# A change to a kernel

A Trainium2 kernel in raw Bass. Each change is traced through the code before it is run; then its result is given, and at the end why.

## The inputs

From the reference program:

~~~python
kernel_name = 'mk_flamingo_gated_d4_seqx_r8_c490f4'
~~~

The reference program's inputs, by name, type and shape:

~~~text
x: float32 [4, 256, 128]
ctx_1024: float32 [4, 256, 128]
g_xattn: float32 [4]
g_ffn: float32 [4]
L0_xattn_Wq: float32 [128, 128]
L0_xattn_bq: float32 [128]
L0_xattn_Wk: float32 [128, 128]
L0_xattn_bk: float32 [128]
L0_xattn_Wv: float32 [128, 128]
L0_xattn_bv: float32 [128]
L0_xattn_Wo: float32 [128, 128]
L0_xattn_bo: float32 [128]
L0_ffn_gate_w: float32 [8, 128]
L0_ffn_we_gate: float32 [8, 128, 128]
L0_ffn_we_up: float32 [8, 128, 128]
L0_ffn_we_down: float32 [8, 128, 128]
L0_ffn_ws_gate: float32 [256, 128]
L0_ffn_ws_up: float32 [256, 128]
L0_ffn_ws_down: float32 [128, 256]
L1_xattn_ptb_gamma: float32 [128]
L1_xattn_W_fused: float32 [128, 2176]
L1_xattn_W_attn_out: float32 [1024, 128]
L1_xattn_W_ff_out: float32 [512, 128]
L1_xattn_ca_gamma: float32 [128]
L1_xattn_ca_ctx_gamma: float32 [128]
L1_xattn_W_q: float32 [128, 1024]
L1_xattn_W_kv: float32 [128, 128]
L1_xattn_W_out: float32 [1024, 128]
L1_ffn_gate_w: float32 [16, 128]
L1_ffn_w1: float32 [16, 128, 512]
L1_ffn_w2: float32 [16, 512, 128]
L2_xattn_Wq: float32 [128, 128]
L2_xattn_bq: float32 [128]
L2_xattn_Wk: float32 [128, 128]
L2_xattn_bk: float32 [128]
L2_xattn_Wv: float32 [128, 128]
L2_xattn_bv: float32 [128]
L2_ffn_gate_w: float32 [8, 128]
L2_ffn_expert_bias: float32 [8]
L2_ffn_w_up: float32 [8, 176, 128]
L2_ffn_w_down: float32 [8, 128, 176]
L2_ffn_shared_w_up: float32 [176, 128]
L2_ffn_shared_w_down: float32 [128, 176]
L3_xattn_Wq: float32 [128, 128]
L3_xattn_bq: float32 [128]
L3_xattn_Wk: float32 [128, 128]
L3_xattn_bk: float32 [128]
L3_xattn_Wv: float32 [128, 128]
L3_xattn_bv: float32 [128]
L3_xattn_Wo: float32 [128, 128]
L3_xattn_bo: float32 [128]
L3_xattn_rel_key_table: float32 [257, 8]
L3_xattn_rel_value_table: float32 [257, 8]
L3_ffn_ln1_w: float32 [128]
L3_ffn_ln2_w: float32 [128]
L3_ffn_wqkv: float32 [192, 128]
L3_ffn_wo: float32 [128, 128]
L3_ffn_gate_w: float32 [8, 128]
L3_ffn_w13: float32 [8, 512, 128]
L3_ffn_w2: float32 [8, 128, 256]
~~~

## The kernel

This version passes the check below. Parts that the changes do not touch are left out, as marked.

~~~python
from contextlib import ExitStack
import numpy as np
import concourse.bass as bass
from concourse import mybir
F32 = mybir.dt.float32
BF16 = mybir.dt.bfloat16
U32 = mybir.dt.uint32
ALU = mybir.AluOpType
ACT = mybir.ActivationFunctionType
X = mybir.AxisListType.X
B, S, D = 4, 256, 128
N = B * S
P = 128
NT = N // P
HALF = 512
H = 16
HD = D // H
DH = 64
E0, E1, E2, E3 = 8, 16, 8, 8
CAP0, CAP1 = 320, 80
FF1 = 512
HID2 = 176
HID2B = HID2 - P
REL = 128
EPS = 1e-5
SLOTS = E1 * CAP1
UNITS = 8
NEG = -3.0e38
STAGES = 8
def half(i):
    return slice(HALF * i, HALF * (i + 1))
def tile(t):
    return slice(P * t, P * (t + 1))
class Counted:
    def __init__(self, sem, past):
        self.sem, self.past = sem, past
def until(eng, counted, n):
    eng.wait_ge(counted.sem, n + counted.past)
class Attention:
    def __init__(self, sems, totals, width, causal, iters, units, staged_by, projected_by):
        self.width, self.causal, self.iters, self.units = width, causal, iters, units
# ... lines 42 to 48 left out
        self.staged = counted("staged", staged_by)
# ... lines 50 to 64 left out
    def qt(self, u):
        return u // 4 % 2
    def key_tiles(self, u):
        return 1 if self.causal and self.qt(u) == 0 else 2
    def count(self, c, u):
        return sum(1 for v in range(u) if c < self.key_tiles(v))
    def ends_group(self, u):
        return u >= 0 and (u + 1) % self.per_group == 0
def wait_count(eng, sem, per, it, n):
    if isinstance(it, int):
        if per * it + n > 0:
# ... lines 76 to 82 stand in the diff
            return ctx.enter_context(nc.sbuf_tensor(name, shape, dt))
        def sem(name):
            return ctx.enter_context(nc.semaphore(name))
        ps = ctx.enter_context(nc.psum_tensor("ps", [P, 8, HALF], F32))
        xT = sb("xT", [P, N])
        ctxT = sb("ctxT", [P, N])
        hT = sb("hT", [P, N])
        h1T = sb("h1T", [P, N])
        sq = sb("sq", [P, N])
        xc = sb("xc", [P, N])
        ident = sb("ident", [P, P])
        identb = sb("identb", [P, P], BF16)
# ... lines 95 to 98 left out
        zerob = sb("zerob", [P, HALF], BF16)
        causalb = sb("causalb", [P, P], BF16)
        cols = sb("cols", [P, 32])
        hmask = sb("hmask", [P, 4])
# ... lines 103 to 106 left out
        iota_e = sb("iota_e", [P, E1])
        slot_of = sb("slot_of", [P, E1])
# ... lines 109 to 111 left out
        w0 = sb("w0", [P, 9, D])
# ... lines 113 to 115 left out
        gw = sb("gw", [P, E0 + E1 + E2 + E3])
# ... lines 117 to 119 left out
        w1 = sb("w1", [P, 8 * D + D + DH + 8 * D + 8 * D + D + DH + 8 * D])
        up2 = sb("up2", [P, E2, HID2], BF16)
        dn2 = sb("dn2", [P, E2, 2, D], BF16)
        arena = sb("arena", [P, 2 * E1 * FF1])
        q_all = sb("q_all", [P, N])
        k_all = sb("k_all", [P, N])
        q_st = sb("q_st", [P, 8, S])
        km = sb("km", [P, 4, S])
# ... lines 128 to 134 left out
        before, causal = onorm[:, 0:P], onorm[:, P:2 * P]
# ... lines 136 to 149 left out
        a_sb = prob[:, 1, :, :].rearrange("p j k -> p (j k)").rearrange("p (i n) -> p i n", i=2)
        c_sb = probT[:, 0, :, :]
        d_sb = probT[:, 1, :, :]
        ld = {k: sem("ld_" + k) for k in ("c", "x", "w0", "m0", "w1", "e1", "w2", "f2", "w3", "m3", "r3", "out")}
# ... lines 154 to 157 left out
        x_done = sem("x_done")
# ... lines 159 to 188 left out
        def link(eng, ins):
            links[0] += 1
            ins.then_inc(chain, 1)
            eng.wait_ge(chain, links[0])
        def norm_pe(pe, k, km_, src, wait_src):
            for i in range(2):
                if km_ is not None:
                    wait_src(pe, i)
                    nc.tensor.matmul(ps[:, i, :], meaner[:, :], src[:, half(i)], start=True, stop=True).then_inc(n_mean, 1)
# ... lines 198 to 207 left out
        def norm_dve(v, k, km_, src, dst, gamma):
            if k:
                v.wait_ge(n_out, 2 * k)
            for i in range(2):
                if km_ is not None:
                    v.wait_ge(n_mean, 2 * km_ + i + 1)
                    nc.vector.tensor_tensor(xc[:, half(i)], src[:, half(i)], ps[:, i, :], ALU.subtract).then_inc(n_cent, 1)
# ... lines 215 to 217 left out
            for i in range(2):
                v.wait_ge(n_wide, 2 * k + i + 1)
                if gamma is None:
                    nc.vector.tensor_tensor(dst[:, half(i)], cen[:, half(i)], ps[:, 2 + i, :], ALU.mult).then_inc(n_out, 1)
                else:
                    nc.vector.scalar_tensor_tensor(dst[:, half(i)], cen[:, half(i)], gamma, ps[:, 2 + i, :],
                                                   ALU.mult, ALU.mult).then_inc(n_out, 1)
        def norm_act(act, k, km_, src, wait_src):
            for i in range(2):
                if km_ is not None:
                    act.wait_ge(n_cent, 2 * km_ + i + 1)
                    nc.scalar.activation(sq[:, half(i)], xc[:, half(i)], ACT.Square).then_inc(n_sq, 1)
                else:
                    wait_src(act, i)
                    nc.scalar.activation(sq[:, half(i)], src[:, half(i)], ACT.Square).then_inc(n_sq, 1)
            act.wait_ge(n_var, k + 1)
            nc.scalar.activation(std[:, :], ps[:, 2, 0:NT], ACT.Sqrt, bias=eps[:, 0:1]).then_inc(n_std, 1)
        def x_ready(k):
            def wait(eng, i):
                if k == 0:
                    eng.wait_ge(ld["x"], 32)
                    eng.wait_ge(ld["c"], 16 * len(loads["c"]))
                    eng.wait_ge(made, 1)
                else:
                    eng.wait_ge(x_done, 2 * (k - 1) + i + 1)
            return wait
        def norm_ready(k):
            def wait(eng, i):
                eng.wait_ge(n_out, 2 * k + i + 1)
# ... lines 247 to 249 left out
        def scores(pe, A, it, u):
            wait_count(pe, A.exped, A.units, it, max(0, u - 1))
            banks = [ps[:, sc_bank(u, 2 * jp), :].rearrange("p (j k) -> p j k", j=2) for jp in range(2)]
            A.score(it, u, banks, A.key_tiles(u) * P).then_inc(A.scored.sem, 1)
        def turn(pe, A, it, u):
            until(pe, A.exped, it * A.units + u + 1)
            for c in range(A.key_tiles(u)):
                wait_count(pe, A.moved[c], A.count(c, A.units), it, A.count(c, u))
                for j in range(4):
                    last = nc.tensor.transpose(ps[:, 4 + c, tile(j)], prob[:, u % 2, j, tile(c)], ident[:, :])
                last.then_inc(A.turned[c].sem, 1)
        def weigh(pe, A, it, u):
# ... lines 262 to 265 left out
            if A.width == HD:
                if u % 4 == 0:
                    until(pe, A.normed, it * A.groups + g)
                for j in range(4):
                    for c in range(last_c + 1):
                        last = nc.tensor.matmul(ps[32 * j:32 * j + HD, 6, tile(u % 4)], A.value(it, u, c, j),
                                                A.probT(it, u, c, j), start=(c == 0), stop=(c == last_c),
                                                skip_group_check=True)
            else:
                until(pe, A.normed, it * A.groups + max(0, g - 1))
                for c in range(last_c + 1):
                    for p in range(2):
                        last = nc.tensor.matmul(ps[DH * p:DH * p + DH, 6 + u % 2, 0:S], A.value(it, u, c, p),
                                                probT[:, u % 2, c, S * p:S * p + S], start=(c == 0), stop=(c == last_c),
                                                skip_group_check=True)
            last.then_inc(A.weighed.sem, 1)
        def spread(pe, A, it, g):
            until(pe, A.widened, it * A.groups + g + 1)
            if A.width == HD:
                until(pe, A.stored, it * A.groups + g)
                for i in range(4):
                    last = nc.tensor.matmul(ps[:, 7, tile(i)], A.inverse(g)[:, tile(i)], ident[:, :], start=True, stop=True)
            else:
                for i in range(2):
                    last = nc.tensor.matmul(ps[:, 6 + g % 2, S + P * i:S + P * i + P], A.inverse(g)[:, tile(i)], ident[:, :],
                                            start=True, stop=True, skip_group_check=True)
            last.then_inc(A.spread.sem, 1)
        def out_project(pe, A, it, g):
            until(pe, A.normed, it * A.groups + g + 1)
            for i in range(4):
                last = nc.tensor.matmul(ps[:, 7, 0:P], A.wo(i), onorm[:, tile(i)], start=(i == 0), stop=(i == 3))
            last.then_inc(A.outed.sem, 1)
# ... lines 298 to 382 left out
        def attn_act(act, A):
            def exps(it, u):
# ... lines 385 to 389 left out
                for j in range(4):
                    s = ps[:, sc_bank(u, j), :].rearrange("p (j k) -> p j k", j=2)[:, j % 2, 0:n]
                    h = at + A.head(j)
                    last = nc.scalar.activation(prob[:, u % 2, j, 0:n], s, ACT.Exp, bias=negmax[:, u % 2, j:j + 1],
                                                accum_out=sums[:, g % 4, h:h + 1])
                last.then_inc(A.exped.sem, 1)
            def widen(it, g):
                until(act, A.inverted, it * A.groups + g + 1)
                wait_count(act, A.spread, A.groups, it, max(0, g - 1))
                nh, w = (H, 32) if A.width == HD else (4, DH)
                nc.scalar.copy(A.inverse(g).rearrange("p (h w) -> p h w", w=w),
                               rsum[:, g % 4, 0:nh].unsqueeze(2).broadcast_to([P, nh, w])).then_inc(A.widened.sem, 1)
            def spread_move(it, g):
                until(act, A.spread, it * A.groups + g + 1)
                wait_count(act, A.normed, A.groups, it, max(0, g - 1))
                src, n = (ps[:, 7, :], HALF) if A.width == HD else (ps[:, 6 + g % 2, S:2 * S], S)
                nc.scalar.copy(rspread[:, g % 2, 0:n], src).then_inc(A.spread_sb.sem, 1)
            def store(it, g):
                until(act, A.outed, it * A.groups + g + 1)
                nc.scalar.copy(A.output(it, g), ps[:, 7, 0:P]).then_inc(A.stored.sem, 1)
            def iteration(it, following):
                for u in range(A.units + 4):
# ... lines 412 to 418 left out
                    if following is not None and u == A.units:
                        A.stage_act(act, following)
                    if A.width == HD and A.ends_group(u - 4):
                        store(it, (u - 4) // A.per_group)
            if A.loop:
                batches(act, A, lambda: A.stage_act(act, 0), iteration)
# ... lines 425 to 431 left out
        attn_sems = {x: sem(f"attn_{x}") for x in ("staged", "projected", "scored", "maxed", "exped", "turned0", "turned1",
# ... lines 433 to 435 left out
        def attention(width, causal, iters, units, staged_by, projected_by, loop):
            A = Attention(attn_sems, attn_totals, width, causal, iters, units, staged_by, projected_by)
            A.loop = loop
            A.inverse = lambda g: km[:, 2 * (g % 2):2 * (g % 2) + 2, :].rearrange("p a s -> p (a s)")
            A.head = lambda j: j
            A.project = A.stage = A.stage_act = A.stage_values = nothing
            A.before_pe = A.after_pe = A.before_dve = A.after_dve = A.before_act = A.after_act = nothing
            A.probT = lambda it, u, c, j: probT[:, u % 2, c, tile(j)]
# ... lines 444 to 473 stand in the diff
            h = 4 * (u % 4) + j
            return v_st[:, c, h * HD:(h + 1) * HD]
# ... lines 476 to 482 stand in the diff
        v0d, t0 = sem("L0_v_done"), sem("L0_t")
        def rope_pe(pe, wt, first, other, wait_h, done, qk_from_h):
            for w in range(4):
                src = hT if w < 2 or qk_from_h else other
                for i in range(2):
                    if w == 0:
                        wait_h(pe, i)
                    nc.tensor.matmul(ps[:, 2 * w + i, :], wt[:, w, :], src[:, half(i)], start=True, stop=True).then_inc(done, 1)
        def rope_dve(v, done, rdy, biases, t):
            for i in range(2):
                for w, dst in ((0, q_all), (2, k_all)):
                    cs = 2 - w
                    v.wait_ge(done, 2 * (w + 1) + i + 1)
                    pair = (a_sb, g_sb) if w == 0 else (c_sb, d_sb)
                    for r, tmp in enumerate(pair):
                        nc.vector.scalar_tensor_tensor(
                            tmp[:, i, :].rearrange("p (b s) -> p b s", b=2),
                            ps[:, 2 * (w + r) + i, :].rearrange("p (b s) -> p b s", b=2),
                            biases[w + r], rope[:, cs + r, :].unsqueeze(1).broadcast_to([P, 2, S]),
                            ALU.add, ALU.mult).then_inc(t, 1)
                    v.wait_ge(t, 4 * i + 2 * (w // 2) + 2)
                    nc.vector.tensor_tensor(dst[:, half(i)], pair[0][:, i, :], pair[1][:, i, :], ALU.add).then_inc(rdy, 1)
        def l0_attn_pe(pe):
            norm_pe(pe, 0, 0, xT, x_ready(0))
            pe.wait_ge(ld["w0"], 16)
            rope_pe(pe, w0, 0, ctxT, norm_ready(0), q0, False)
            pe.wait_ge(k0, 4)
            for t in range(NT):
                mm = nc.tensor.matmul(ps[:, t // 4, tile(t % 4)], ctxT[:, tile(t)], w0[:, 4, :], start=True, stop=True)
            mm.then_inc(v0, 1)
            attn_pe(pe, A0)
        def values_dve(v, layer, done, vd, heads, width):
            v.wait_ge(done, 1)
            n = heads * width
            for i in range(2):
                o = v_all[:, 4 * i:4 * i + 4, 0:n]
                src = ps[:, i, :].rearrange("p (t n) -> p t n", t=4)[:, :, 0:n]
                if layer is None:
                    nc.vector.tensor_copy(o, src).then_inc(vd, 1)
                else:
                    nc.vector.tensor_tensor(o, src, bv[:, layer:layer + 1, 0:n].broadcast_to([P, 4, n]), ALU.add).then_inc(vd, 1)
        def residual(v, k, i, y, gate, bias, tmp):
# ... lines 525 to 527 left out
            nc.vector.scalar_tensor_tensor(xT[:, half(i)], y, gates[:, gate:gate + 1], xT[:, half(i)],
                                           ALU.mult, ALU.add).then_inc(x_done, 1)
        def l0_attn_dve(v):
            v.wait_ge(ld["c"], 16 * len(loads["c"]))
            v.sem_inc(attn_sems["normed"], 1)
            nc.vector.memset(eps[:, :], EPS)
            nc.vector.memset(zerob[:, :], 0.0)
            nc.vector.memset(ones[:, :], 1.0)
            nc.vector.memset(onesb[:, :], 1.0)
            nc.vector.tensor_copy(identb[:, :], ident[:, :])
            nc.vector.tensor_copy(beforeb[:, :], before[:, :])
            nc.vector.tensor_copy(causalb[:, :], causal[:, :]).then_inc(made, 1)
# ... lines 540 to 545 stand in the diff
            attn_dve(v, A0)
            v.wait_ge(gated, 1)
            for i in range(2):
                until(v, A0.stored, 2 * B)
                residual(v, 0, i, att[:, half(i)], 0, col(C_BO0), a_sb[:, i, :])
        def l0_attn_act(act):
            act.wait_ge(ld["c"], 16 * len(loads["c"]))
            act.sem_inc(attn_sems["stored"], 1)
# ... lines 554 to 560 stand in the diff
        def logits_pe(pe, k, first, e, done):
            for t in range(NT):
                pe.wait_ge(n_out, 2 * k + t // 4 + 1)
                mm = nc.tensor.matmul(ps[:, 4, t * e:(t + 1) * e], hT[:, tile(t)], gw[:, first:first + e], start=True, stop=True)
            mm.then_inc(done, 1)
        def softmax_dve(v, e, done, shifted, exped):
            v.wait_ge(done, 1)
            z = by_tile(ps[:, 4, 0:NT * e], e)
            link(v, nc.vector.tensor_reduce(small[:, 0, :], z, X, ALU.max))
            nc.vector.tensor_tensor(lg[:, :, 0:e], z, small[:, 0, :].unsqueeze(2).broadcast_to([P, NT, e]),
                                    ALU.subtract).then_inc(shifted, 1)
# ... lines 572 to 574 left out
            link(v, nc.vector.tensor_tensor(lg[:, :, 0:e], lg[:, :, 0:e],
                                            small[:, 2, :].unsqueeze(2).broadcast_to([P, NT, e]), ALU.mult))
# ... lines 577 to 579 left out
        def choose(v, src, e, ks):
            for t in range(NT):
                ins = nc.vector.max(top8[:, t, :], src[:, t, 0:e])
            link(v, ins)
            for t in range(NT):
                ins = nc.vector.max_index(idx8[:, t, :], top8[:, t, :], src[:, t, 0:e])
            link(v, ins)
            link(v, nc.vector.tensor_copy(idxf[:, :, :], idx8[:, :, 0:2]))
            for k in range(ks):
                ins = nc.vector.tensor_tensor(oh[:, k, :, 0:e], iota_e[:, 0:e].unsqueeze(1).broadcast_to([P, NT, e]),
                                              idxf[:, :, k:k + 1].broadcast_to([P, NT, e]), ALU.is_equal)
# ... lines 591 to 593 left out
        def ranks_pe(pe, e, sel_ready, done):
            pe.wait_ge(sel_ready, 1)
            flat = selb[:, :, 0:e]
            nc.tensor.matmul(by_tile(ps[:, 5, 0:NT * e], e), beforeb[:, :], flat, start=True, stop=False, skip_group_check=True)
            for t in range(NT - 1):
                mm = nc.tensor.matmul(by_tile(ps[:, 5, (t + 1) * e:NT * e], e), onesb[:, :],
                                      selb[:, t:t + 1, 0:e].broadcast_to([P, NT - 1 - t, e]),
                                      start=False, stop=(t == NT - 2), skip_group_check=True)
            mm.then_inc(done, 1)
        class Mlp:
            upped, silued, mixed, acted, downed = (sem(f"mlp_{x}") for x in ("upped", "silued", "mixed", "acted", "downed"))
            def __init__(self, counted, base, experts, parts, weighed):
# ... lines 606 to 609 left out
        def mlp_pe(pe, M, before_first):
# ... lines 611 to 622 left out
            def down(n):
                e, i, c = M.units[n]
                pe.wait_ge(M.acted, M.counted + n + 1)
                nc.tensor.matmul(ps[:, i, :], M.weights(e, c, 2), a_sb[:, n % 2, :], start=(e == 0 and c == 0),
                                 stop=((e, c) == M.last), skip_group_check=True).then_inc(M.downed, 1)
# ... lines 628 to 639 left out
        def mlp_dve(v, M):
            for n in range(len(M.units)):
# ... lines 642 to 646 left out
                if M.weighed:
                    v.wait_ge(M.mixed, M.counted + n + 1)
                    ins = nc.vector.tensor_tensor(a_sb[:, n % 2, :], a_sb[:, n % 2, :],
                                                  ps[:, 6 + n // M.parts % 2, :], ALU.mult).then_inc(M.acted, 1)
# ... lines 651 to 653 left out
        r0 = [sem(f"R0_{x}") for x in ("logits", "shifted", "exped", "chosen", "ranked", "ready")]
        M0 = Mlp(0, 0, 10, 1, True)
        def l0_ffn_pe(pe):
# ... lines 657 to 659 left out
            def first(pe):
                pe.wait_ge(ld["m0"], 16)
# ... lines 662 to 667 left out
        def l0_ffn_dve(v):
# ... lines 669 to 681 left out
            nc.vector.tensor_tensor(comb[:, :, 0:E0], lg[:, :, 0:E0], lg2[:, :, 0:E0], ALU.mult).then_inc(r0[5], 1)
# ... lines 683 to 689 left out
        def wide(causal, base, q_src, k_src):
            A = attention(DH, causal, B, UNITS, 6, 9, True)
            A.head = lambda j: j // 2 + 2 * (j % 2)
            def project(pe, it, part):
                cols_ = bass.ds(it * S, S)
                for c in (range(8), (8,))[part]:
                    src = q_src if c < 8 else k_src
                    nc.tensor.matmul(ps[:, c // 2, (c % 2) * S:(c % 2 + 1) * S], w1[:, base + P * c:base + P * c + P],
                                     src[:, cols_], start=True, stop=True).then_inc(A.projected.sem, 1)
            def stage(v, it):
                for c in range(0, 4, 2):
                    until(v, A.projected, it * 9 + c + 2)
                    nc.vector.tensor_copy(q_st[:, c:c + 2, :].rearrange("p c s -> p (c s)"),
                                          ps[:, c // 2, :]).then_inc(A.staged.sem, 1)
                until(v, A.projected, it * 9 + 9)
                nc.vector.tensor_scalar(km[:, 0, :], ps[:, 4, 0:S], DH ** -0.5, None, ALU.mult).then_inc(A.staged.sem, 1)
            def stage_values(v, it):
                nc.vector.tensor_copy(v_st[:, :, 0:DH], v_all[:, bass.ds(it * 2, 2), 0:DH]).then_inc(A.staged.sem, 1)
            def stage_act(act, it):
                for c in range(4, 8, 2):
                    until(act, A.projected, it * 9 + c + 2)
                    nc.scalar.copy(q_st[:, c:c + 2, :].rearrange("p c s -> p (c s)"),
                                   ps[:, c // 2, :]).then_inc(A.staged.sem, 1)
            def score(it, u, banks, nk):
                for s in range(2):
                    for jp, o in enumerate(banks):
                        r = slice(DH * jp, DH * jp + DH)
                        last = nc.tensor.matmul(o[:, s, 0:nk], q_st[r, 2 * (u % 4) + s, tile(A.qt(u))], km[r, 0, 0:nk],
                                                start=True, stop=True)
                    for o in banks:
                        if causal:
                            last = nc.tensor.matmul(o[:, s, nk - P:nk], identb[:, :], causalb[:, :],
# ... lines 722 to 745 left out
        def l1_attn_pe(pe):
# ... lines 747 to 749 left out
            def first(pe):
                pe.wait_ge(ld["w1"], 32)
# ... lines 752 to 766 left out
        def l1_attn_dve(v):
# ... lines 768 to 772 left out
            for i in range(2):
                nc.vector.tensor_tensor(h1T[:, half(i)], h1T[:, half(i)], ps[:, i, :], ALU.add).then_inc(y1, 1)
# ... lines 775 to 778 left out
            for i in range(2):
                v.wait_ge(v1[0][2], i + 1)
                nc.vector.tensor_tensor(h1T[:, half(i)], h1T[:, half(i)], ps[:, i, :], ALU.add).then_inc(y1, 1)
# ... lines 782 to 788 left out
        r1 = [sem(f"R1_{x}") for x in ("logits", "shifted", "exped", "chosen", "ranked", "ready")]
# ... lines 790 to 801 left out
        def l1_ffn_pe(pe):
# ... lines 803 to 843 left out
            for e in range(E1):
                pe.wait_ge(f1["out"], e + 1)
                for i in range(2):
                    n = 2 * e + i
                    pe.wait_ge(f1["pick"], n + 1)
                    nc.tensor.matmul(ps[:, 2 + i, :], eo[0:CAP1, tile(e)], pick[0:CAP1, n % 4, :],
                                     start=(e == 0), stop=(e == E1 - 1), skip_group_check=True).then_inc(f1["y"], 1)
        def l1_ffn_act(act):
# ... lines 852 to 854 left out
            for i in range(2):
                nc.scalar.copy(htok[:, half(i)], ps[:, i, :]).then_inc(f1["tokens"], 1)
            for w, dst in enumerate((slotB, weightB)):
                act.wait_ge(f1["spread"], w + 1)
                for i in range(2):
                    nc.scalar.copy(dst[:, half(i)], ps[:, (6, 0)[w] + i, :]).then_inc(f1["spread_sb"], 1)
# ... lines 861 to 865 left out
        def l1_ffn_dve(v):
# ... lines 867 to 878 left out
            nc.vector.scalar_tensor_tensor(slot, idxf[:, :, 0], float(CAP1), small[:, 4, :], ALU.mult, ALU.add).then_inc(r1[5], 1)
# ... lines 880 to 899 left out
            v.wait_ge(f1["y"], 2 * E1)
# ... lines 901 to 914 left out
        def l2_attn_pe(pe):
            norm_pe(pe, 7, 7, xT, x_ready(4))
            pe.wait_ge(ld["w2"], 32)
# ... lines 918 to 964 left out
        def l2_attn_act(act):
            norm_act(act, 7, 7, xT, None)
            for i in range(2):
                act.wait_ge(a2["proj"], 5 + i)
                nc.scalar.activation(k_all[:, half(i)], ps[:, 4 + i, :], ACT.Identity, bias=col(C_BK2)).then_inc(a2["kext"], 1)
# ... lines 970 to 975 left out
        def l2_attn_dve(v):
            norm_dve(v, 7, 7, xT, hT, None)
            for i in range(2):
                v.wait_ge(a2["proj"], 1 + i)
                nc.vector.tensor_scalar(q_all[:, half(i)], ps[:, i, :], col(C_BQ2), None, ALU.add).then_inc(a2["q"], 1)
            for i in range(2):
                v.wait_ge(a2["proj"], 3 + i)
                v.wait_ge(a2["q"], 1 + i)
                nc.vector.scalar_tensor_tensor(prod[:, half(i)], ps[:, 2 + i, :], col(C_BK2), q_all[:, half(i)],
                                               ALU.add, ALU.mult).then_inc(a2["prod"], 1)
            for w, dst in enumerate((v_tok, v_ext)):
                for i in range(2):
                    v.wait_ge(a2["vals"], 2 * w + i + 1)
                    nc.vector.tensor_tensor(dst[:, 4 * i:4 * i + 4, :], ps[:, (6, 0)[w] + i, :].rearrange("p (t n) -> p t n", t=4),
                                            bv[:, 1:2, :].broadcast_to([P, 4, D]), ALU.add).then_inc(a2[("vtok", "vext")[w]], 1)
            v.wait_ge(a2["vtok"], 2)
            def mix(t):
# ... lines 993 to 999 left out
                nc.vector.tensor_scalar(o, o, rsum[:, t % 2, 1:2], None, ALU.mult).then_inc(a2["mixed"], 1)
# ... lines 1001 to 1011 left out
        r2 = [sem(f"R2_{x}") for x in ("logits", "exped", "ready")]
# ... lines 1013 to 1024 left out
        def l2_ffn_pe(pe):
# ... lines 1026 to 1030 left out
            for i in range(2):
# ... lines 1032 to 1037 left out
                for c in range(2):
                    m = widths[c]
                    pe.wait_ge(f2["ssq"], 2 * i + c + 1)
                    nc.tensor.matmul(ps[:, i, :], sh_dn[0:m, c, :], sr[c][0:m, :], start=(c == 0), stop=False,
                                     skip_group_check=True).then_inc(f2["y"], 1)
# ... lines 1043 to 1069 left out
            def add(n):
                pe.wait_ge(f2["rounded"], n + 1)
                nc.tensor.matmul(ps[:, n % 2, :], identb[:, :], yb[n % 2], start=False, stop=(n >= n2 - 2),
                                 skip_group_check=True).then_inc(f2["summed"], 1)
# ... lines 1074 to 1084 left out
        def l2_ffn_act(act):
# ... lines 1086 to 1095 left out
            for n in range(n2 + 1):
# ... lines 1097 to 1103 left out
                if n >= 1:
# ... lines 1105 to 1107 left out
                    nc.scalar.copy(yb[(n - 1) % 2], ps[:, 4 + (n - 1) % 2, :]).then_inc(f2["rounded"], 1)
        def l2_ffn_dve(v):
# ... lines 1110 to 1116 left out
            nc.vector.tensor_tensor(comb[:, :, 0:E2], lg[:, :, 0:E2], oh[:, 2, :, 0:E2], ALU.mult).then_inc(r2[2], 1)
            for i in range(2):
                for c in range(2):
                    m = widths[c]
                    v.wait_ge(f2["srelu"], 2 * i + c + 1)
                    nc.vector.tensor_tensor(sr[c][0:m, :], sr[c][0:m, :], sr[c][0:m, :], ALU.mult).then_inc(f2["ssq"], 1)
            def scale(n):
# ... lines 1124 to 1126 left out
                nc.vector.tensor_tensor(xin[n % 2], hT[:, half(n % 2)], ps[:, 6 + n % 2, :], ALU.mult).then_inc(f2["scale"], 1)
            scale(0)
            for n in range(n2):
# ... lines 1130 to 1133 left out
                for c in range(2):
                    m = widths[c]
                    v.wait_ge(f2["relu"], 2 * n + c + 1)
                    nc.vector.tensor_tensor(hq[n % 2][c][0:m, :], hr[n % 2][c][0:m, :], hr[n % 2][c][0:m, :],
                                            ALU.mult).then_inc(f2["square"], 1)
# ... lines 1139 to 1141 left out
        a3 = {x: sem(f"A3_{x}") for x in ("proj", "q", "v", "v_done", "km", "spreadq", "rk", "rk_sb0", "rk_sb1", "split", "kept", "rv", "rv_sb",
# ... lines 1143 to 1154 left out
        def score3(it, u, banks, nk):
# ... lines 1156 to 1159 left out
            for jp, o in enumerate(banks):
                for s in range(2):
                    for c in range(2):
                        last = nc.tensor.matmul(o[:, s, tile(c)], rel[:, c, H * b + 4 * g + 2 * jp + s, :], ident[:, :],
# ... lines 1164 to 1168 left out
        A3x.score, A3x.value, A3x.wo = score3, value3, lambda i: w3x[:, 4 + i, :]
# ... lines 1170 to 1191 left out
        def rel_scores_move(eng, copy, it, c):
            for o in range(16):
                n = 32 * it + 2 * o + c
                eng.wait_ge(a3["rk"], n + 1)
                copy(rel[:, c, :, 8 * o:8 * o + 8],
                     ps[:, n % 8, :].rearrange("p (h q) -> p h q", q=8)).then_inc(a3[f"rk_sb{c}"], 1)
        def split_queries(v, w):
            for g in range(2):
                src = q_all[:, :].rearrange("p (b w g q) -> p w g b q", b=B, w=2, g=2)[:, w, g, :, :]
                rest = a_sb[:, g, 0:S].rearrange("p (b q) -> p b q", b=B)
# ... lines 1202 to 1204 left out
                nc.vector.tensor_tensor(qparts[:, w, 2, g, :, :], rest, qparts[:, w, 1, g, :, :],
                                        ALU.subtract).then_inc(a3["split"], 1)
        def split_distances(v):
            n = 2 * S - 1
            k0, k1, k2 = (c_sb[:, 0, 256 * i:256 * i + 256].bitcast(BF16)[:, 0:n] if i < 2 else
                          c_sb[:, 1, 0:256].bitcast(BF16)[:, 0:n] for i in range(3))
            rest = d_sb[:, 0, 0:n]
# ... lines 1212 to 1217 left out
            nc.vector.scalar_tensor_tensor(relk, k2, smask[:, 2:3], k1, ALU.mult, ALU.add).then_inc(a3["split"], 1)
        def rel_values_pe(pe, it):
            until(pe, A3x.stored, 4 * (it + 1))
            for q in range(QH):
                for g in range(2):
                    for c in range(2):
                        mm = nc.tensor.matmul(ps[QH * g:QH * g + B * H, 0, HD * q:HD * q + HD], rel[:, c, :, QH * g + q],
                                              relv[:, c, P * it + QH * g + q, :], start=(c == 0), stop=(c == 1),
                                              skip_group_check=True)
# ... lines 1227 to 1243 left out
        def rel_values_dve(v, it):
            v.wait_ge(a3["rv"], it + 1)
            nc.vector.tensor_copy(rv_sb[:, 0:HALF], ps[:, 0, :]).then_inc(a3["rv_sb"], 1)
# ... lines 1247 to 1259 left out
            nc.vector.tensor_tensor(o, o, ps[:, 4, :].rearrange("p (b s) -> p b s", b=B), ALU.add).then_inc(a3["att"], 1)
# ... lines 1261 to 1268 left out
        def l3_attn_pe(pe):
            norm_pe(pe, 9, 9, xT, x_ready(6))
            for w, src in enumerate((hT, ctxT)):
                for i in range(2):
                    if w == 0:
                        pe.wait_ge(n_out, 19 + i)
                    nc.tensor.matmul(ps[:, 2 * w + i, :], w3x[:, w, :], src[:, half(i)], start=True, stop=True).then_inc(a3["proj"], 1)
# ... lines 1276 to 1280 left out
            pe.wait_ge(a3["km"], 8)
            attn_pe(pe, A3x)
        def l3_attn_dve(v):
            norm_dve(v, 9, 9, xT, hT, None)
            for i in range(2):
                v.wait_ge(a3["proj"], 1 + i)
                nc.vector.tensor_scalar(q_all[:, half(i)], ps[:, i, :], col(C_BQ3), HD ** -0.5, ALU.add, ALU.mult).then_inc(a3["q"], 1)
# ... lines 1288 to 1291 left out
            for i in range(2):
                v.wait_ge(a3["proj"], 3 + i)
                for j in range(4):
                    nc.vector.tensor_scalar(km_all[:, j, half(i)], ps[:, 2 + i, :], col(C_BK3), hmask[:, j:j + 1],
                                            ALU.add, ALU.mult).then_inc(a3["km"], 1)
            values_dve(v, 2, a3["v"], a3["v_done"], H, HD)
            attn_dve(v, A3x)
            v.wait_ge(a3["att"], 2)
            for i in range(2):
                residual(v, 6, i, att[:, half(i)], 6, col(C_BO3), a_sb[:, i, :])
# ... lines 1302 to 1304 left out
        def l3_attn_sp(sp):
            for it in range(2):
                sp.wait_ge(a3["split"], 2 * (it + 1))
                sp.dma_start(qscratch[it].rearrange("k g f n -> f k g n"),
                             qparts[:, it, :, :, :, :].rearrange("p k g b q -> p k g (b q)")).then_inc(a3["kept"], 16)
                sp.wait_ge(a3["kept"], 16 * (it + 1))
                if it:
                    sp.wait_ge(a3["rk"], 32)
                for g in range(2):
                    for i, k in enumerate(QPART):
                        r = 64 * g + HD * i
# ... lines 1316 to 1322 stand in the diff
        def l3_ffn_pe(pe):
            norm_pe(pe, 10, 10, xT, x_ready(7))
            norm_pe(pe, 11, None, h1T, None)
            pe.wait_ge(ld["w3"], 16)
            rope_pe(pe, w3f[:, 0:4 * D].rearrange("p (w n) -> p w n", w=4), 0, None, norm_ready(11), s3["qk"], True)
            pe.wait_ge(s3["qk_done"], 4)
            for t in range(NT):
                mm = nc.tensor.matmul(ps[:, t // 4, (t % 4) * P:(t % 4) * P + 32], hT[:, tile(t)], w3f[:, 4 * D:4 * D + 32],
                                      start=True, stop=True)
            mm.then_inc(s3["v"], 1)
            attn_pe(pe, A3f)
            norm_pe(pe, 12, None, h1T, None)
            logits_pe(pe, 12, E0 + E1 + E2, E3, r3[0])
            def first(pe):
                pe.wait_ge(ld["m3"], 16)
                pe.wait_ge(r3[3], 1)
            mlp_pe(pe, M3, first)
# ... lines 1340 to 1346 stand in the diff
            mlp_act(act, M3)
        def l3_ffn_dve(v):
            norm_dve(v, 10, 10, xT, h1T, None)
# ... lines 1350 to 1355 stand in the diff
            attn_dve(v, A3f)
            for i in range(2):
                until(v, A3f.stored, 2 * B)
                nc.vector.tensor_tensor(h1T[:, half(i)], h1T[:, half(i)], att[:, half(i)], ALU.add).then_inc(s3["x2"], 1)
            norm_dve(v, 12, None, h1T, hT, col(C_LN2))
            softmax_dve(v, E3, r3[0], r3[1], r3[2])
            choose(v, lg, E3, 2)
            link(v, nc.vector.tensor_tensor(small[:, 3, :], top8[:, :, 0], top8[:, :, 1], ALU.add))
            link(v, nc.vector.reciprocal(small[:, 4, :], small[:, 3, :]))
            link(v, nc.vector.tensor_tensor(lg[:, :, 0:E3], lg[:, :, 0:E3],
                                            small[:, 4, :].unsqueeze(2).broadcast_to([P, NT, E3]), ALU.mult))
            nc.vector.tensor_tensor(comb[:, :, 0:E3], lg[:, :, 0:E3], oh[:, 2, :, 0:E3], ALU.mult).then_inc(r3[3], 1)
            mlp_dve(v, M3)
            v.wait_ge(M3.downed, M3.counted + len(M3.units))
            for i in range(2):
                link(v, nc.vector.tensor_tensor(h1T[:, half(i)], h1T[:, half(i)], ps[:, i, :], ALU.add))
                residual(v, 7, i, h1T[:, half(i)], 7, None, None)
        progs["pe"] += [l2_attn_pe, l2_ffn_pe, l3_attn_pe, l3_ffn_pe]
        progs["dve"] += [l2_attn_dve, l2_ffn_dve, l3_attn_dve, l3_ffn_dve]
        progs["act"] += [l2_attn_act, l2_ffn_act, l3_attn_act, l3_ffn_act]
        block = ctx.enter_context(nc.Block())
        @block.sync
        def _(sp):
            def load(*groups):
# ... lines 1380 to 1386 stand in the diff
            if STAGES > 3:
                sp.wait_ge(x_done, 6)
                load("e1b")
            if STAGES > 5:
                sp.wait_ge(x_done, 8)
                load("r3")
            if STAGES > 6:
                l3_attn_sp(sp)
# ... lines 1395 to 1400 stand in the diff
            sp.wait_ge(ld["out"], 32)
        @block.gpsimd
        def _(pool):
            if STAGES > 1:
                pool.wait_ge(ld["f2"], 32)
                nc.gpsimd.tensor_copy(up2[:, :, :].rearrange("p e n -> p (e n)"), mA[:, 0:E2 * HID2]).then_inc(narrowed, 1)
                nc.gpsimd.tensor_copy(dn2[:, :, :, :].rearrange("p e c n -> p (e c n)"),
                                      mA[:, E2 * HID2:E2 * HID2 + E2 * 2 * D]).then_inc(narrowed, 1)
        @block.tensor
        def _(pe):
            for f in progs["pe"][0:STAGES]:
                f(pe)
        @block.vector
        def _(v):
            for f in progs["dve"][0:STAGES]:
                f(v)
        @block.scalar
# ... lines 1418 to 1424 stand in the diff
    i = np.arange(P)
# ... lines 1426 to 1432 stand in the diff
    return {
        "ident": np.eye(P),
        "meaner": np.full((P, P), 1.0 / P),
        "before": (i[:, None] < i[None, :]),
        "causal": np.where(i[:, None] >= i[None, :], 0.0, NEG),
        "hmask": (i[:, None] % 32 // HD == np.arange(4)[None, :]),
        "smask": (np.array([0, 0, 0, 1, 1, 2, 3, 3])[i % 64 // HD][:, None] == np.arange(3)[None, :]),
        "rope": np.stack([c, s, c * scale, s * scale], 1),
        "iota": np.arange(SLOTS)[None],
        "slot_of": i[:, None] + CAP1 * np.arange(E1)[None, :],
    }
def kernel(**inputs):
# ... lines 1445 to 1448 left out
    zero = np.zeros(D, np.float32)
    c["xT"] = w["x"].reshape(N, D).T
    c["ctxT"] = w["ctx_1024"].reshape(N, D).T
    c["gates"] = np.stack([w["g_xattn"], w["g_ffn"]], 1).reshape(1, 8)
    def quadrants(wo):
        parts = np.zeros((4, 4, 32, D), np.float32)
# ... lines 1455 to 1464 stand in the diff
    c["bv"] = np.stack([w["L0_xattn_bv"], w["L2_xattn_bv"], w["L3_xattn_bv"]])[None]
    c["gw"] = np.concatenate([w["L0_ffn_gate_w"], w["L1_ffn_gate_w"], w["L2_ffn_gate_w"], w["L3_ffn_gate_w"]]).T
    c["ebias"] = w["L2_ffn_expert_bias"][None]
    def lhs(x):
        return x.transpose(2, 0, 1)
    m0 = [np.concatenate([w["L0_ffn_we_gate"], w["L0_ffn_ws_gate"].reshape(2, P, D)]),
          np.concatenate([w["L0_ffn_we_up"], w["L0_ffn_ws_up"].reshape(2, P, D)]),
          np.concatenate([w["L0_ffn_we_down"], w["L0_ffn_ws_down"].reshape(D, 2, P).transpose(1, 0, 2)])]
    c["m0"] = np.stack([lhs(m) for m in m0], 2).reshape(P, -1)
# ... lines 1474 to 1477 left out
    ff = fu[:, H * DH + 2 * DH:]
    c["w1"] = np.concatenate(
        attn1(fu[:, :H * DH], fu[:, H * DH:H * DH + 2 * DH], w["L1_xattn_W_attn_out"])
        + attn1(wq, w["L1_xattn_W_kv"], w["L1_xattn_W_out"]), 1)
    parts = [np.stack([ff[:, HALF + P * e:HALF + P * e + P], ff[:, P * e:P * e + P],
                       w["L1_xattn_W_ff_out"][P * e:P * e + P]], 1) for e in range(4)]
    c["m1"] = np.stack(parts, 1).reshape(P, -1)
    c["e1"] = np.concatenate([w["L1_ffn_w1"].transpose(1, 0, 2).reshape(P, -1),
                              w["L1_ffn_w2"].reshape(E1, 4, P, D).transpose(2, 0, 1, 3).reshape(P, -1)], 1)
    c["w2x"] = np.stack([w["L2_xattn_Wq"], w["L2_xattn_Wk"], w["L2_xattn_Wv"]], 1)
# ... lines 1488 to 1493 left out
    sd[0] = w["L2_ffn_shared_w_down"].T[:P]
    sd[1, :HID2B] = w["L2_ffn_shared_w_down"].T[P:]
    c["sh2"] = np.concatenate([w["L2_ffn_shared_w_up"].T, sd[0], sd[1]], 1)
    c["w3x"] = np.stack([w["L3_xattn_Wq"], w["L3_xattn_Wk"], w["L3_xattn_Wv"], w["L3_xattn_Wo"]]
                        + quadrants(w["L3_xattn_Wo"]), 1)
    c["relk"] = np.zeros((2, 64, 2 * S - 1), np.float32)
    c["relk"][:, :6 * HD] = np.tile(w["L3_xattn_rel_key_table"][_REL_ROWS].T, (6, 1))
    c["relk"] = c["relk"].reshape(P, -1)
    c["relv"] = w["L3_xattn_rel_value_table"][_REL_IDS].transpose(1, 0, 2, 3)
# ... lines 1503 to 1509 stand in the diff
    c["m3"] = m3.transpose(4, 0, 1, 2, 3).reshape(P, -1)
    nc = _bacc.Bacc("TRN2", target_bir_lowering=False, num_devices=1)
    arrays, args = {}, {}
    for name, x in c.items():
        x = np.ascontiguousarray(x)
        arrays[f"in_{name}"] = x
# ... lines 1516 to 1521 stand in the diff
~~~

## The check

Each version is built for the chip and then run in the instruction-level simulator with its race detector on. The run must end, and the outputs must be finite and agree with the reference within bounds. A version can fail by a data race, a semaphore race, a deadlock, NaN or inf, wrong values, a read of memory that it has not written, or a refusal by the build. The simulator fills memory that was never written with NaN and refuses most reads of bytes that still belong to an earlier tile.

## Change 1, to the kernel above

~~~diff
--- before.py
+++ after.py
@@ -76,7 +76,7 @@
             until(eng, sem, per * it + n)
     elif n > 0:
         until(eng, sem, it * per + n)
-def build(nc, a, out, qscratch):
+def build(nc, a, out, qscratch, qkscratch):
     ctx = ExitStack()
     with ctx:
         def sb(name, shape, dt=F32):
@@ -444,30 +444,68 @@
             A.moved_to = lambda it, u, c: probT[:, u % 2, c, :]
             A.moved_from = lambda c: ps[:, 4 + c, :]
             return A
-        def narrow(causal, value, wo):
-            A = attention(HD, causal, B, UNITS, 6, 0, True)
+        SLOT_PARTS = ((0, 3, 0), (3, 6, 1), (6, 8, 2))
+        part = {x: sem(f"part_{x}") for x in ("cut", "rest", "done", "kept", "landed0", "landed1")}
+        parts = arena[:, 0:3 * N].bitcast(BF16).rearrange("p (i x k n) -> p i x k n", i=2, x=2, k=3)
+        qk6 = arena[:, E1 * FF1:].bitcast(BF16).rearrange("p (x h n) -> p x h n", x=2, h=8)
+        q6_st = q_st[:, 0:4, :].rearrange("p c s -> p (c s)").bitcast(BF16).rearrange("p (h s) -> p h s", h=8)
+        k6_st = km[:, :, :].rearrange("p j s -> p (j s)").bitcast(BF16).rearrange("p (h s) -> p h s", h=8)
+        def part_act(act, layer, ready):
+            for j in range(4):
+                i, x = j // 2, j % 2
+                src = (q_all, k_all)[x][:, half(i)]
+                act.wait_ge(ready, j + 1)
+                nc.scalar.copy(parts[:, i, x, 0, :], src).then_inc(part["cut"], 1)
+                act.wait_ge(part["rest"], 4 * layer + j + 1)
+                nc.scalar.copy(parts[:, i, x, 1, :], a_sb[:, j % 2, :]).then_inc(part["cut"], 1)
+        def part_dve(v, layer):
+            for j in range(4):
+                i, x = j // 2, j % 2
+                src, rest = (q_all, k_all)[x][:, half(i)], a_sb[:, j % 2, :]
+                v.wait_ge(part["cut"], 8 * layer + 2 * j + 1)
+                nc.vector.tensor_tensor(rest, src, parts[:, i, x, 0, :], ALU.subtract).then_inc(part["rest"], 1)
+                v.wait_ge(part["cut"], 8 * layer + 2 * j + 2)
+                nc.vector.tensor_tensor(parts[:, i, x, 2, :], rest, parts[:, i, x, 1, :], ALU.subtract).then_inc(part["done"], 1)
+        def part_sp(sp, layer):
+            for i in range(2):
+                for x in range(2):
+                    sp.wait_ge(part["done"], 4 * layer + 2 * i + x + 1)
+                    for s0, s1, k in SLOT_PARTS:
+                        src = (parts[:, i, x, 0:s1 - s0, :] if x == 0 else
+                               parts[:, i, x, k:k + 1, :].broadcast_to([P, s1 - s0, HALF]))
+                        sp.dma_start(qkscratch[layer, i, x, s0:s1].rearrange("s f n -> f s n"), src).then_inc(part["kept"], 16)
+                sp.wait_ge(part["kept"], 16 * 6 * (2 * layer + i + 1))
+                for x in range(2):
+                    rows = qkscratch[layer, i, x].rearrange("s (d g h) n -> g (s d) h n", d=HD, g=2)
+                    for g in range(2):
+                        sp.dma_start(qk6[64 * g:64 * g + 64, x, :, half(i)], rows[g]).then_inc(part[f"landed{i}"], 16)
+        def narrow(layer, causal, value, wo):
+            A = attention(HD, causal, B, UNITS, 3, 0, True)
             def score(it, u, banks, nk):
-                g = u % 4
+                r = slice(64 * (u % 4 // 2), 64 * (u % 4 // 2) + 64)
                 for jp, o in enumerate(banks):
-                    last = nc.tensor.matmul(o[:, :, 0:nk], q_st[32 * g:32 * g + 32, 0, tile(A.qt(u))],
-                                            km[32 * g:32 * g + 32, 2 * jp:2 * jp + 2, 0:nk], start=True, stop=True)
-                for o in banks:
-                    if causal:
-                        last = nc.tensor.matmul(o[:, :, nk - P:nk], identb[:, :],
-                                                causalb[:, :].unsqueeze(1).broadcast_to([P, 2, P]),
-                                                start=False, stop=True, skip_group_check=True)
+                    for s in range(2):
+                        h = (4 * (u % 4) + 2 * jp + s) % 8
+                        last = nc.tensor.matmul(o[:, s, 0:nk], q6_st[r, h, tile(A.qt(u))], k6_st[r, h, 0:nk],
+                                                start=True, stop=True)
+                        if causal:
+                            last = nc.tensor.matmul(o[:, s, nk - P:nk], identb[:, :], causalb[:, :],
+                                                    start=False, stop=True, skip_group_check=True)
                 return last
+            def parts_landed(eng, it):
+                eng.wait_ge(part["landed0"], 16 * 4 * (layer + 1))
+                if not (isinstance(it, int) and it == 0):
+                    eng.wait_ge(part["landed1"], 16 * 4 * (layer + 1))
+            def stage(v, it):
+                parts_landed(v, it)
+                nc.vector.tensor_copy(k6_st, qk6[:, 1, :, bass.ds(it * S, S)]).then_inc(A.staged.sem, 1)
             def stage_values(v, it):
                 nc.vector.tensor_copy(v_st[:, :, :], v_all[:, bass.ds(it * 2, 2), :]).then_inc(A.staged.sem, 1)
             def stage_act(act, it):
-                nc.scalar.copy(q_st[:, 0, :], q_all[:, bass.ds(it * S, S)]).then_inc(A.staged.sem, 1)
-            def stage(v, it):
-                for j in range(4):
-                    nc.vector.tensor_scalar(km[:, j, :], k_all[:, bass.ds(it * S, S)], hmask[:, j:j + 1], None,
-                                            ALU.mult).then_inc(A.staged.sem, 1)
-            A.stage = stage
-            A.score, A.stage_values, A.stage_act, A.value, A.wo = score, stage_values, stage_act, value, wo
-            A.inverse = lambda g: q_st[:, 2 + 2 * (g % 2):4 + 2 * (g % 2), :].rearrange("p a s -> p (a s)")
+                parts_landed(act, it)
+                nc.scalar.copy(q6_st, qk6[:, 0, :, bass.ds(it * S, S)]).then_inc(A.staged.sem, 1)
+            A.score, A.stage, A.stage_values, A.stage_act, A.value, A.wo = score, stage, stage_values, stage_act, value, wo
+            A.inverse = lambda g: q_st[:, 4 + 2 * (g % 2):6 + 2 * (g % 2), :].rearrange("p a s -> p (a s)")
             A.output = lambda it, g: att[:, bass.ds(it * S + g * P, P)]
             return A
         def value_narrow(it, u, c, j):
@@ -476,7 +514,7 @@
         def value_grouped(it, u, c, j):
             h = u % 4
             return v_st[:, c, h * HD:(h + 1) * HD]
-        A0 = narrow(False, value_narrow, lambda i: w0[:, 5 + i, :])
+        A0 = narrow(0, False, value_narrow, lambda i: w0[:, 5 + i, :])
         def clear_bank(v):
             nc.vector.memset(ps[:, 6, :], 0.0)
         q0, k0, v0 = sem("L0_qk"), sem("L0_qk_done"), sem("L0_v")
@@ -540,6 +578,7 @@
             norm_dve(v, 0, 0, xT, hT, None)
             rope_dve(v, q0, k0, [col(C_BQ0), col(C_BQR0), col(C_BK0), col(C_BKR0)], t0)
             v.wait_ge(k0, 4)
+            part_dve(v, 0)
             values_dve(v, 0, v0, v0d, H, HD)
             v.wait_ge(v0d, 2)
             clear_bank(v)
@@ -554,7 +593,7 @@
             nc.scalar.activation(gates[:, :], gates[:, :], ACT.Tanh).then_inc(gated, 1)
             act.wait_ge(made, 1)
             norm_act(act, 0, 0, xT, x_ready(0))
-            act.wait_ge(k0, 4)
+            part_act(act, 0, k0)
             attn_act(act, A0)
         def by_tile(ap, e):
             return ap.rearrange("p (t e) -> p t e", e=e)
@@ -1316,7 +1355,7 @@
                         sp.dma_start(qd[r:r + HD, :, :, :].rearrange("d h b q -> d h (b q)"),
                                      qscratch[it, k, g].rearrange("(h d) n -> d h n", d=HD)).then_inc(a3["spreadq"], 16)
         w3f = w0[:, :, :].rearrange("p w n -> p (w n)")
-        A3f = narrow(True, value_grouped, lambda i: w3f[:, 4 * D + 32 + i * D:5 * D + 32 + i * D])
+        A3f = narrow(1, True, value_grouped, lambda i: w3f[:, 4 * D + 32 + i * D:5 * D + 32 + i * D])
         s3 = {x: sem(f"F3_{x}") for x in ("qk", "qk_done", "t", "v", "v_done", "x2")}
         r3 = [sem(f"R3_{x}") for x in ("logits", "shifted", "exped", "ready")]
         M3 = Mlp(28, 0, E3, 2, True)
@@ -1340,7 +1379,7 @@
         def l3_ffn_act(act):
             norm_act(act, 10, 10, xT, None)
             norm_act(act, 11, None, h1T, norm_ready(10))
-            act.wait_ge(s3["qk_done"], 4)
+            part_act(act, 1, s3["qk_done"])
             attn_act(act, A3f)
             norm_act(act, 12, None, h1T, lambda e, i: e.wait_ge(s3["x2"], i + 1))
             softmax_act(act, E3, r3[1], r3[2])
@@ -1350,6 +1389,7 @@
             norm_dve(v, 11, None, h1T, hT, col(C_LN1))
             rope_dve(v, s3["qk"], s3["qk_done"], [0.0, 0.0, 0.0, 0.0], s3["t"])
             v.wait_ge(s3["qk_done"], 4)
+            part_dve(v, 1)
             values_dve(v, None, s3["v"], s3["v_done"], 4, HD)
             v.wait_ge(s3["v_done"], 2)
             clear_bank(v)
@@ -1380,7 +1420,10 @@
                 for group in groups:
                     for dst, src in loads[group]:
                         sp.dma_start(dst, src).then_inc(ld[group], 16)
-            load("c", "x", "w0", "m0", "w1", "w2", "e1a")
+            load("c", "x", "w0", "m0", "w1", "w2")
+            part_sp(sp, 0)
+            sp.wait_ge(x_done, 2)
+            load("e1a")
             if STAGES > 1:
                 sp.wait_ge(x_done, 4)
                 load("f2", "w3")
@@ -1395,6 +1438,7 @@
             if STAGES > 7:
                 until(sp, A3x.scored, 32)
                 load("m3")
+                part_sp(sp, 1)
             for i in range(2):
                 sp.wait_ge(x_done, 2 * STAGES - 1 + i)
                 sp.dma_start(out[:, half(i)], xT[:, half(i)]).then_inc(ld["out"], 16)
@@ -1418,7 +1462,8 @@
         def _(act):
             for f in progs["act"][0:STAGES]:
                 f(act)
-_TURN = [8 * (e // 8) + (e % 8 + 4) % 8 for e in range(D)]
+_BY_DIM = [HD * (f % H) + f // H for f in range(D)]
+_TURN = [8 * (e // 8) + (e % 8 + 4) % 8 for e in _BY_DIM]
 _REL_ROWS = [int(np.clip(-(m - (S - 1)), -REL, REL)) + REL for m in range(2 * S - 1)]
 _REL_IDS = np.clip(np.arange(S)[:, None] - np.arange(S)[None, :], -REL, REL).T.reshape(2, P, S) + REL
 def constants():
@@ -1426,7 +1471,7 @@
     inv = (1.0 / 10000.0 ** (np.arange(0, HD, 2, dtype=np.float32) / HD)).astype(np.float32)
     ang = np.arange(S, dtype=np.float32)[:, None] * inv[None, :]
     cos, sin = np.cos(ang), np.sin(ang)
-    e = i % HD
+    e = i // H
     c = cos[:, e % 4].T
     s = sin[:, e % 4].T * np.where(e < 4, -1.0, 1.0)[:, None]
     scale = HD ** -0.5
@@ -1455,10 +1500,10 @@
         parts[:, :, :HD] = wo.reshape(4, 4, HD, D)
         return list(parts.reshape(4, P, D))
     p = w["L0_xattn_Wq"], w["L0_xattn_Wk"]
-    c["w0"] = np.stack([p[0].T, p[0][_TURN].T, p[1].T, p[1][_TURN].T, w["L0_xattn_Wv"].T]
+    c["w0"] = np.stack([p[0][_BY_DIM].T, p[0][_TURN].T, p[1][_BY_DIM].T, p[1][_TURN].T, w["L0_xattn_Wv"].T]
                        + quadrants(w["L0_xattn_Wo"].T), 1)
     c["cols"] = np.stack([
-        w["L0_xattn_bq"], w["L0_xattn_bq"][_TURN], w["L0_xattn_bk"], w["L0_xattn_bk"][_TURN], w["L0_xattn_bo"],
+        w["L0_xattn_bq"][_BY_DIM], w["L0_xattn_bq"][_TURN], w["L0_xattn_bk"][_BY_DIM], w["L0_xattn_bk"][_TURN], w["L0_xattn_bo"],
         w["L1_xattn_ptb_gamma"], w["L1_xattn_ca_gamma"], w["L1_xattn_ca_ctx_gamma"],
         w["L2_xattn_bq"], w["L2_xattn_bk"], w["L3_xattn_bq"], w["L3_xattn_bk"], w["L3_xattn_bo"],
         w["L3_ffn_ln1_w"], w["L3_ffn_ln2_w"]] + [zero] * 17, 1)
@@ -1503,7 +1548,7 @@
     f = w["L3_ffn_wqkv"]
     q, k, v = f[:D], f[D:D + 32], f[D + 32:]
     kx = k.reshape(4, 1, HD, D).repeat(4, 1).reshape(D, D)
-    c["w3f"] = np.concatenate([q.T, q[_TURN].T, kx.T, kx[_TURN].T, v.T] + quadrants(w["L3_ffn_wo"].T), 1)
+    c["w3f"] = np.concatenate([q[_BY_DIM].T, q[_TURN].T, kx[_BY_DIM].T, kx[_TURN].T, v.T] + quadrants(w["L3_ffn_wo"].T), 1)
     w13, w2 = w["L3_ffn_w13"], w["L3_ffn_w2"]
     m3 = np.stack([np.stack([w13[:, P * j:P * j + P], w13[:, 256 + P * j:256 + P * j + P], w2[:, :, P * j:P * j + P]], 1)
                    for j in range(2)], 1)
@@ -1516,6 +1561,7 @@
         args[name] = nc.dram_tensor(f"in_{name}", x.shape, mybir.dt.from_np(x.dtype), kind="ExternalInput").ap()
     out = nc.dram_tensor("out_0", (D, N), F32, kind="ExternalOutput").ap()
     qscratch = nc.dram_tensor("qscratch", (2, 3, 2, D, B * P // 2), BF16, kind="Internal").ap()
-    build(nc, args, out, qscratch)
+    qkscratch = nc.dram_tensor("qkscratch", (2, 2, 2, 8, D, HALF), BF16, kind="Internal").ap()
+    build(nc, args, out, qscratch, qkscratch)
     r = _run(nc, [arrays], core_ids=[0])
     return np.ascontiguousarray(r.results[0]["out_0"].T).reshape(B, S, D)
~~~

### Trace

1. The diff in order.
   - `build` takes `qkscratch`.
   - `narrow` takes `layer`. New semaphores `part_cut/rest/done/kept/landed0/landed1`. New views: `parts` (arena, first 3072 fp32), `qk6` (arena from 8192), `q6_st` (`q_st` 0:4), `k6_st` (`km`).
   - New `part_act`, `part_dve`, `part_sp`. `score`, `stage`, `stage_act` are rewritten, `staged_by` goes 6 to 3, and the inverse moves to `q_st` 4:8.
   - `A0` is layer 0, `A3f` layer 1. Part calls are added on ACT, DVE and SP in both layers.
   - `e1a` loads after `x_done` 2.
   - `_BY_DIM` permutes wq, wk, biases and rope.
   - A DRAM tensor (2,2,2,8,128,512) bf16 is added.

2. View sizes. `parts`: 3·1024 fp32 is 6144 bf16, and 2·2·3·512 = 6144. `qk6`: 16384−8192 = 8192 fp32 is 16384 bf16 = 2·8·1024. `q6_st` is 1024 fp32 = 2048 bf16 = 8·256; `k6_st` likewise. `parts` ends at 3072, below 8192, so the two are disjoint. All are views, so SBUF does not grow.

3. Part handshake, layer 0. ACT waits `ready` j+1. `rope_dve` increments in the order q half 0, k half 0, q half 1, k half 1, which matches i=j//2, x=j%2. ACT cuts (cut=1), DVE subtracts (rest=1), ACT cuts the second part (cut=2), DVE writes the third (done=1). At j=3 the waits are cut 7, rest 4, cut 8, done 4. Layer 1 starts at cut 8+1, rest 4+1. The counts agree, and each wait names the one producer that can raise it.

4. Does `rest` in `a_sb[:, j%2]` lose data at j=2? ACT's read of j=0 ended before cut=2, which DVE waited for. DVE's own read for `done` 1 precedes its `rest` 2 increment, ACT waits for `rest` 2 before it raises cut=4, and DVE waits for cut 4 before the j=2 write. At j=0, `v.wait_ge(k0, 4)` closes rope's use of `a_sb`. At j=3 ACT continues into attention, and `a_sb` is `prob[:, 1]`. Its exp needs scores, and PE needs DVE's `staged` increments, which follow `part_dve` on that queue. Ordered.

5. `part_sp`. Per i there are two x times three slots, six DMAs of 16. `wait_ge(part["kept"], 16 * 6 * (2 * layer + i + 1))` is 96, 192, 288, 384. The i=1 DMAs are issued only after the i=0 total, so a partial completion cannot fill another's count. The Trainium skill on DMA requires the full completion count before a dependent read, and this is that. `landed{i}` gets four DMAs, 64 per layer; the waits are 64 and 128, each a full total.

6. Slot maths. x=0 slots 0–2 take q0,q1,q2; 3–5 again; 6–7 take q0,q1. x=1 takes k0 thrice, k1 thrice, k2 twice. The products cover all but q2k2, so precision is near fp32.

7. Layout. Rows are `"s (d g h) n -> g (s d) h n"`. The s stride is 128·512 = 65536, the d stride 16·512 = 8192, and 8·8192 = 65536, so (s d) is one regular step. Feature f = 16d + head: `_BY_DIM[f] = HD*(f%16)+f//16` gives head f%16, dim f//16. Rope uses `e = i // H`, the same dim. `_TURN` rotates by 4 within the head for that order. Biases, kx and q are permuted alike; wv is not, and values still index `h * HD`. Consistent.

8. Score heads. u=0, jp=0, s=0: r=0:64, h=0. u=1, jp=1, s=1: head 7. u=2: r=64:128, h=(8)%8=0, head 8. u=3, last: head 15, h=7. Both operands start at the same partition, a legal row tile. PSUM per bank: `start=True` for s=0, causal add, then `start=True` for s=1. Could the second clear destroy s=0? It clears bits, not data, and s=0's group has already had its causal addition, so nothing is lost.

9. `staged` count: stage 1, stage_values 1, stage_act 1 = 3 = `staged_by`. With it=0 only half 0 is awaited, and batch 0 occupies columns 0:256 of it. Batch 1 also awaits `landed1`, a superset. Batch 3 reads 768:1024, covered by `landed1`.

10. `q_st` overlap: q uses 0:4; the inverse uses 4:6 and 6:8, 512 columns each. No shared column. `km` no longer holds masked keys here; wide's inverse in `km` belongs to another layer.

11. Deadlock on SP. `part_sp(0)` waits on DVE work that needs c, x and w0, issued before it. m0, w1 and w2 precede it too. `e1a` then waits x_done 2, the end of layer 0 attention, which needs no later load in printed lines. `part_sp(1)` follows m3, and the output waits come after it. No cycle.

12. Does `arena` hold other live data? `e1a` was formerly loaded at the start and now waits for x_done 2, after parts and qk6 are consumed. `e1b` waits x_done 6. Does m0 or m1, loaded at the start, sit in the second half under `qk6`? The `mA` declaration is left out. `M0` has 10 units and `M3` counts from 28, and `Mlp` takes a base, which fits m0 and m1 stacked in `mA`. The printed lines do not put `mA` in the arena, nor rule it out. For layer 1, m3 lands before the parts are cut, again in an unprinted place. `rel` is finished before x_done 7, on which the layer 3 FFN's first norm depends. This remains open only through unseen lines.

13. Operand legality. ACT and DVE write bf16 to SBUF, not PSUM. DMAs are bf16 to bf16 on SP, so no cast. A source broadcast is allowed by the Trainium skill on DMA. Each DMA's runs are 1 KiB, with few descriptors per engine.

14. Weighing. Semaphore totals, layout, head mapping and PSUM grouping all agree. The riskiest new access is `qk6` read in `stage`, closed by `eng.wait_ge(part["landed0"], 16 * 4 * (layer + 1))` and its `landed1` twin. The remaining doubt is arena aliasing in unprinted lines, which would show as a race. The forecast is a pass.

Verdict before the run: it passes the check (chance of passing: 77 in 100).

### Result

The version passed the check.

## Why change 1 passed

A near version failed with a semaphore race:

~~~text
SemaphoreRace: SP (I-84) waits for semaphore $145 part_kept >= 48, which can be met by SP (I-76) (incremented it to 16), SP (I-77) (incremented it to 32), SP (I-78) (incremented it to 48) and also by SP (I-80) (incremented it to 64), SP (I-81) (incremented it to 80), SP (I-82) (incremented it to 96): on hardware the wait may pass after either.
~~~

From that version to this one:

~~~diff
--- before.py
+++ after.py
@@ -27,5 +27,5 @@
 UNITS = 8
 NEG = -3.0e38
-STAGES = 1
+STAGES = 8
 def half(i):
     return slice(HALF * i, HALF * (i + 1))
@@ -446,5 +446,5 @@
             return A
         SLOT_PARTS = ((0, 3, 0), (3, 6, 1), (6, 8, 2))
-        part = {x: sem(f"part_{x}") for x in ("cut", "rest", "done", "kept", "landed")}
+        part = {x: sem(f"part_{x}") for x in ("cut", "rest", "done", "kept", "landed0", "landed1")}
         parts = arena[:, 0:3 * N].bitcast(BF16).rearrange("p (i x k n) -> p i x k n", i=2, x=2, k=3)
         qk6 = arena[:, E1 * FF1:].bitcast(BF16).rearrange("p (x h n) -> p x h n", x=2, h=8)
@@ -475,9 +475,9 @@
                                parts[:, i, x, k:k + 1, :].broadcast_to([P, s1 - s0, HALF]))
                         sp.dma_start(qkscratch[layer, i, x, s0:s1].rearrange("s f n -> f s n"), src).then_inc(part["kept"], 16)
+                sp.wait_ge(part["kept"], 16 * 6 * (2 * layer + i + 1))
                 for x in range(2):
-                    sp.wait_ge(part["kept"], 16 * 3 * (4 * layer + 2 * i + x + 1))
                     rows = qkscratch[layer, i, x].rearrange("s (d g h) n -> g (s d) h n", d=HD, g=2)
                     for g in range(2):
-                        sp.dma_start(qk6[64 * g:64 * g + 64, x, :, half(i)], rows[g]).then_inc(part["landed"], 16)
+                        sp.dma_start(qk6[64 * g:64 * g + 64, x, :, half(i)], rows[g]).then_inc(part[f"landed{i}"], 16)
         def narrow(layer, causal, value, wo):
             A = attention(HD, causal, B, UNITS, 3, 0, True)
@@ -494,6 +494,7 @@
                 return last
             def parts_landed(eng, it):
-                halves = 1 if isinstance(it, int) and it == 0 else 2
-                eng.wait_ge(part["landed"], 16 * 4 * (2 * layer + halves))
+                eng.wait_ge(part["landed0"], 16 * 4 * (layer + 1))
+                if not (isinstance(it, int) and it == 0):
+                    eng.wait_ge(part["landed1"], 16 * 4 * (layer + 1))
             def stage(v, it):
                 parts_landed(v, it)
~~~

The easiest place to break was `part_sp`. Six DMAs into `qkscratch` raise `part["kept"]` for each half, and DMAs that read the same bytes back follow. The line that keeps it right is `sp.wait_ge(part["kept"], 16 * 6 * (2 * layer + i + 1))`. At layer 0, half 0, it asks for 96, which is everything issued so far, so no subset can meet it; half 1 is issued only afterwards.

The near version waited inside the x loop for `16 * 3 * (4 * layer + 2 * i + x + 1)`, first 48, with all six DMAs already issued. The message names that wait, `part_kept >= 48`, and says that I-76 to I-78 or I-80 to I-82 can meet it. The rule is in the message, and the Trainium skill on DMA agrees: two DMAs in flight that share a semaphore can fill each other's count.

The single `landed` had a similar form: a wait for 64 on a counter that half 1's DMAs also raise. The split into `landed0` and `landed1` makes each layer-0 wait a full total of 64. The message does not report that pair, so no run shows it failing.

On a chip. No chip run of this version is shown, and a pass in the simulator leaves that open.

The trace in hindsight. The forecast was right. Step 5 decided it: 96 is the full total of the DMAs issued before the wait, and half 1 comes after it. Steps 5 and 9 together close both counters that the near version shared.

Step 12 is false in "rel is finished before x_done 7, on which the layer 3 FFN's first norm depends". `x_ready(7)` waits for `2 * (k - 1) + i + 1`, which is 13 and 14. The same step's "`M0` has 10 units" is also wrong: 10 is the experts argument of `Mlp`, and `down` unpacks a unit as `e, i, c`, so the units run over the halves as well. Its "m3 lands before the parts are cut" has no printed wait behind it: the only printed wait for `ld["m3"]` is in `first` of `l3_ffn_pe`, ahead of the MLP.

Step 12's aliasing doubt rested on unprinted arena and `mA` lines; the pass settles it for the checker only. Step 10's "wide's inverse in `km`" is printed only as the default `A.inverse` that `attention` sets; `wide` stages keys in `km[:, 0, :]`, which that default covers for even `g`, so whether `wide` replaces it rests on left-out lines.

To carry over. When a change adds several DMAs that raise one semaphore, check that each increment a wait does not count is ordered after that wait or after the increments it counts, as when the wait asks for the sum of all increments issued before it and the rest are issued after it, or that each group has its own semaphore; otherwise a partial count can be met by another DMA of the batch.
